# A change to a kernel

A Trainium2 kernel in Tile. Each change is traced through the code before it is run; then its result is given, and at the end why.

## The inputs

The reference program's inputs, by name, type and shape:

~~~text
L0_attn_x: float32 [4, 512, 256]
L0_attn_Wq_down: float32 [256, 48]
L0_attn_q_norm_w: float32 [48]
L0_attn_Wq_up: float32 [48, 2048]
L0_attn_Wq_rope: float32 [256, 1024]
L0_attn_Wkv_down: float32 [256, 64]
L0_attn_kv_norm_w: float32 [64]
L0_attn_Wk_up: float32 [64, 2048]
L0_attn_Wv_up: float32 [64, 2048]
L0_attn_Wk_rope: float32 [256, 1024]
L0_attn_Wout: float32 [2048, 256]
L0_ffn_gate_w: float32 [16, 256]
L0_ffn_W1: float32 [16, 176, 256]
L0_ffn_W2: float32 [16, 256, 176]
L0_ffn_W3: float32 [16, 176, 256]
L0_ffn_Ws1: float32 [352, 256]
L0_ffn_Ws2: float32 [256, 352]
L0_ffn_Ws3: float32 [352, 256]
L0_c: float32 [4, 256]
L0_wmod: float32 [256, 1536]
~~~

## The kernel

This version passes the check below.

~~~python
from collections import deque
from contextlib import ExitStack
from itertools import chain
import numpy as np
import concourse.bass as bass
import concourse.tile as tile
from concourse import mybir
from concourse.bass import ts
from concourse.masks import make_identity
from concourse._compat import with_exitstack
F32 = mybir.dt.float32
I32 = mybir.dt.int32
AF = mybir.ActivationFunctionType
ALU = mybir.AluOpType
AX = mybir.AxisListType
PSUM = bass.MemoryType.PSUM
DRAM = bass.MemoryType.DRAM
P = 128
B, S, D = 4, 512, 256
NT = S // P
KD = D // P
H, HD, RD = 16, 128, 64
NPAIR = H // 2
DQ, DKV = 48, 64
E, I = 16, 176
NG, TOPG, TOPK = 4, 2, 4
SH = 2 * I
NB = B * NT
T = B * S
I2 = I // 2
NFS = (SH + P - 1) // P
LASTS = SH - (NFS - 1) * P
LAG = 2
CAP = T + P
XS = E * CAP + P
NTILE = (T * TOPK + E * (P - 1)) // P
PARTS = [-((E * (P - 1) - n * S * TOPK) // P) for n in range(2, B)]
FROM = [0] + PARTS + [NTILE]
SURE = (T * TOPK + E * P // 2) // P
NWORD = max(-(-(b - a) // 6) for a, b in zip(FROM, FROM[1:]))
WORD = 6
WE, WX = KD * 2 * I, KD * 2 * I + 2 * D
ROW = D + 2
NOWHERE = 1 << 20
BIG = 2.0**60
TINY = 2.0**-120
LN_EPS = 1e-5
RMS_EPS = 1e-6
ROUTE_STEPS = 3
AHEAD = 2
BESIDE = (5, 14)
PADS = {PARTS[-1] - 7: (0, 1), PARTS[-1] - 5: (2, 3)}
ARRIVE = [8, 9, 10, 11, 0, 1, 2, 3, 12, 13, 14, 15, 4, 5, 6, 7]
LAST = (
    "s2 a8 s2 a9 a10 s2 a11 g0 v1 s2 a12 s2 a13 s2 a14 s2 a15 s3 v2 s3 g3 s3 v4 v5 s3 g6 s3 v7 s3 s3"
)
XT = 6
THETA = 10000.0
SCALE = (HD + RD) ** -0.5
SWAP = [i ^ 1 for i in range(32)]
@with_exitstack
def adaln_block(ctx: ExitStack, tc: tile.TileContext, a: dict):
    nc = tc.nc
    const = ctx.enter_context(tc.tile_pool(name="const", bufs=1))
    ident = const.tile([P, P], F32, name="ident")
    make_identity(nc, ident)
    x = const.tile([P, B * NT, D], F32, name="x")
    gw = const.tile([P, KD, E], F32, name="gw")
    tie = const.tile([P, E, E], F32, name="tie")
    tri = const.tile([P, P], F32, name="tri")
    ones = const.tile([P, P], F32, name="ones")
    kth = const.tile([P, TOPK, E], F32, name="kth")
    first = const.tile([P, E], F32, name="first")
    number = const.tile([P, 1], F32, name="number")
    dest = const.tile([P, NB, TOPK, 2], I32, name="dest")
    modT = const.tile([P, 4, B], F32, name="modT")
    run = const.tile([P, E], F32, name="run")
    half = const.tile([P, 2 * NT], F32, name="half")
    nc.vector.memset(half, -0.5)
    dram = ctx.enter_context(tc.tile_pool(name="dram", bufs=1, space=DRAM))
    xs = dram.tile([XS, ROW], F32, name="xs")
    ys = dram.tile([T * TOPK, D], F32, name="ys")
    modd = dram.tile([B, 4, D], F32, name="modd")
    h2d = dram.tile([B, P, KD, S], F32, name="h2d")
    tabs = [dram.tile([1, FROM[i + 1] - FROM[i]], I32, name=f"tab{i}") for i in range(B - 1)]
    used = dram.tile([1, E], I32, name="used")
    rdd = dram.tile([B * NPAIR, 2 * NT, P], F32, name="rdd")
    fill = const.tile([P, ROW], F32, name="fill")
    taken = const.tile([P, E], F32, name="taken")
    psum = ctx.enter_context(tc.tile_pool(name="psum", bufs=2, space=PSUM))
    one = ctx.enter_context(tc.tile_pool(name="one", bufs=1))
    mx = ctx.enter_context(tc.tile_pool(name="mx", bufs=XT))
    w = one.tile([P, E, WX], F32, name="w")
    room_left = [w.rearrange("p e n -> p (e n)")]
    def inside(*shape):
        n = int(np.prod(shape))
        at = room_left[0].shape[1] - n
        v = room_left[0][:, at:]
        room_left[0] = room_left[0][:, 0:at]
        dims = "abc"[: len(shape)]
        return v.rearrange(f"p ({' '.join(dims)}) -> p {' '.join(dims)}", **{k: m for k, m in zip(dims[1:], shape[1:])})
    packs = const.tile([P, NWORD], F32, name="packs")
    count = const.tile([1, 1], I32, name="count")
    words = [const.tile([1, NWORD], I32, name=f"words{i}") for i in range(B - 1)]
    x_dram = a["x"].rearrange("b (t p) d -> p (b t) d", p=P)
    out_dram = a["out"].rearrange("b (t p) d -> p (b t) d", p=P)
    def rsqrt(out, var, n):
        nc.gpsimd.tensor_tensor(out, var, half[:, 0:n], ALU.pow)
    def norm(pool, b, name, tag, out):
        late = name == f"f{B - 1}"
        st = pool.tile([P, NT, 6], F32, tag="st", name=f"st_{name}")
        mv = pool.tile([P, NT, 2], F32, tag="mv", name=f"mv_{name}")
        for t in range(NT):
            nc.vector.bn_stats(st[:, t, :], x[:, b * NT + t, :])
            nc.vector.bn_aggr(mv[:, t, :], st[:, t, :])
            yield
        ve = pool.tile([P, NT], F32, tag="ve", name=f"ve_{name}")
        nc.vector.tensor_scalar(ve, mv[:, :, 1], LN_EPS, None, ALU.add)
        rs = pool.tile([P, NT], F32, tag="rs", name=f"rs_{name}")
        rsqrt(rs, ve, NT)
        nb = pool.tile([P, NT], F32, tag="nb", name=f"nb_{name}")
        xn = pool.tile([P, NT, D], F32, tag=tag, name=f"xn_{name}")
        out.append(xn)
        for _ in range(3 if late else 1):
            yield LAG
        nc.vector.scalar_tensor_tensor(nb, mv[:, :, 0], -1.0, rs, ALU.mult, ALU.mult)
        yield
        for t in range(NT):
            nc.scalar.activation(
                xn[:, t, :], x[:, b * NT + t, :], AF.Identity, bias=nb[:, t : t + 1], scale=rs[:, t : t + 1]
            )
            if t % 2 or late:
                yield
    rows = {}
    steps = {kind: deque() for kind in ("down", "route", "rows")}
    def spread(b):
        rows[b] = one.tile([P, 3, D], F32, tag="rows", name=f"rows_{b}")
        nc.sync.dma_start(rows[b], modd[b : b + 1, 0:3, :].to_broadcast([P, 3, D]))
    rows4 = [one.tile([P, 2 * ROW], F32, name=f"rows4_{i}") for i in range(4)]
    def spare(i, *shape):
        dims = "abc"[: len(shape)]
        return rows4[i][:, 0 : int(np.prod(shape))].rearrange(
            f"p ({' '.join(dims)}) -> p {' '.join(dims)}", **{k: n for k, n in zip(dims[1:], shape[1:])}
        )
    def rank(name, s, n, out):
        r = one.tile([P, NT, n], F32, tag="rk", name=f"rk_{name}")
        out.append(r)
        step = min(NT, 2 * E * E // n**2)
        for t in range(0, NT, step):
            shape = [P, step, n, n]
            sj = s[:, t : t + step].unsqueeze(2).to_broadcast(shape)
            si = s[:, t : t + step].unsqueeze(3).to_broadcast(shape)
            gr = spare(2, *shape[1:])
            nc.vector.tensor_tensor(gr, sj, si, ALU.subtract)
            if n > NG:
                yield
            nc.vector.tensor_tensor(
                gr, gr, tie[:, 0:n, 0:n].unsqueeze(1).to_broadcast(shape), ALU.is_gt
            )
            if n > NG:
                yield
            nc.vector.tensor_reduce(r[:, t : t + step], gr, AX.X, ALU.add)
            yield
    def scatter(row, to, b):
        i = nc.gpsimd.indirect_dma_start(
            out=xs[:, :], out_offset=bass.IndirectOffsetOnAxis(ap=to, axis=0),
            in_=row, in_offset=None, bounds_check=XS - 1, oob_is_err=False,
        )
        tc.declare_no_dep(i.ins, group="scatter", reason="each row is written once")
        tc.add_to_no_dep_group("scatter", i.ins)
        tc.declare_no_dep(i.ins, group="pad", reason="those rows are no token's")
        if b > 1:
            tc.declare_no_dep(i.ins, group=f"part{b - 2}", reason="those tiles hold tokens of batches before")
            tc.add_to_no_dep_group(f"batch{b}", i.ins)
    def route(b):
        xn = []
        yield from norm(one, b, f"f{b}", f"xn{b % 2}", xn)
        xn = xn[0]
        h2T = one.tile([P, KD, S], F32, tag="h2T", name=f"h2T_{b}")
        engine = nc.gpsimd if b < B - 1 else nc.vector
        for t in range(NT):
            engine.tensor_tensor(xn[:, t, :], xn[:, t, :], rows[b][:, 2, :], ALU.mult)
            engine.tensor_tensor(xn[:, t, :], xn[:, t, :], rows[b][:, 1, :], ALU.add)
            yield LAG if t == NT - 1 else 0
        for k in range(KD):
            pt = psum.tile([P, S], F32, tag="st", bufs=4, name=f"pf_{b}_{k}")
            for t in range(NT):
                nc.tensor.transpose(pt[:, ts(t, P)], xn[:, t, ts(k, P)], ident)
            yield
            nc.scalar.copy(h2T[:, k, :], pt)
            yield LAG * k
        nc.scalar.dma_start(h2d[b], h2T)
        pg = psum.tile([P, NT, E], F32, tag="st", bufs=4, name=f"pgate_{b}")
        for t in range(NT):
            for k in range(KD):
                nc.tensor.matmul(
                    pg[:, t, :], h2T[:, k, ts(t, P)], gw[:, k, :],
                    start=(k == 0), stop=(k == KD - 1),
                )
        yield
        s = one.tile([P, NT, E], F32, tag="s", name=f"s_{b}")
        if b < B - 1:
            nc.scalar.activation(s, pg, AF.Exp, scale=-1.0)
            yield
            nc.vector.tensor_scalar(s, s, 1.0, 1.0 / BIG, ALU.add, ALU.mult)
            nc.vector.reciprocal(s, s)
        else:
            nc.scalar.activation(s, pg, AF.Sigmoid)
            yield
            nc.vector.tensor_scalar(s, s, BIG, None, ALU.mult)
        gs = one.tile([P, NT, NG], F32, tag="gs", name=f"gs_{b}")
        nc.vector.tensor_reduce(gs, s.rearrange("p t (g e) -> p t g e", g=NG), AX.X, ALU.max)
        gm = []
        yield from rank(f"g{b}", gs, NG, gm)
        gm = gm[0]
        nc.vector.tensor_scalar(gm, gm, float(TOPG), None, ALU.is_lt)
        ms = one.tile([P, NT, E], F32, tag="ms", name=f"ms_{b}")
        nc.vector.tensor_tensor(
            ms.rearrange("p t (g e) -> p t g e", g=NG),
            s.rearrange("p t (g e) -> p t g e", g=NG),
            gm.unsqueeze(3).to_broadcast([P, NT, NG, E // NG]), ALU.mult,
        )
        r = []
        yield from rank(f"e{b}", ms, E, r)
        r = r[0]
        sel = one.tile([P, NT, E], F32, tag="sel", name=f"sel_{b}")
        nc.vector.tensor_scalar(sel, r, float(TOPK), None, ALU.is_lt)
        yield LAG
        pp = psum.tile([P, NT, E], F32, tag="st", bufs=4, name=f"ppos_{b}")
        nc.tensor.matmul(pp, tri, sel, start=True, stop=False)
        nc.tensor.matmul(
            pp, ones, run.unsqueeze(1).to_broadcast([P, NT, E]), start=False, stop=False
        )
        for t in range(NT - 1):
            nc.tensor.matmul(
                pp[:, t + 1 :, :], ones, sel[:, t, :].unsqueeze(1).to_broadcast([P, NT - 1 - t, E]),
                start=False, stop=(t == NT - 2),
            )
        yield
        sums = one.tile([P, E], F32, tag="sums", name=f"sums_{b}")
        nc.vector.tensor_reduce(sums, sel.rearrange("p t e -> p e t"), AX.X, ALU.add)
        nc.vector.tensor_tensor(run, run, sums, ALU.add)
        if b:
            yield
            yield from schedule(b - 1)
        yield
        sv = one.tile([P, NT, 2, E], F32, tag="sv", name=f"sv_{b}")
        nc.vector.tensor_tensor(
            sv[:, :, 0, :], pp, first.unsqueeze(1).to_broadcast([P, NT, E]), ALU.add
        )
        nc.vector.tensor_tensor(sel, sel, s, ALU.mult)
        tot = one.tile([P, NT], F32, tag="tot", name=f"tot_{b}")
        nc.vector.tensor_reduce(tot, sel, AX.X, ALU.add)
        rt = one.tile([P, NT], F32, tag="rt", name=f"rt_{b}")
        nc.vector.reciprocal(rt, tot)
        nc.vector.tensor_tensor(
            sv[:, :, 1, :], sel, rt.unsqueeze(2).to_broadcast([P, NT, E]), ALU.mult
        )
        yield
        shape = [P, NT, TOPK, E]
        eq = spare(3, *shape[1:])
        nc.vector.tensor_tensor(
            eq, r.unsqueeze(2).to_broadcast(shape), kth.unsqueeze(1).to_broadcast(shape),
            ALU.is_equal,
        )
        yield
        sw = one.tile([P, NT, TOPK], F32, tag="sw", name=f"sw_{b}")
        to = dest[:, b * NT : (b + 1) * NT]
        for i in range(2):
            m = spare(2, *shape[1:])
            nc.vector.tensor_tensor(
                m, eq, sv[:, :, i, :].unsqueeze(2).to_broadcast(shape), ALU.mult
            )
            nc.vector.tensor_reduce(
                (sw, to[:, :, :, 0].bitcast(F32))[i], m, AX.X, ALU.add
            )
            yield
        si = one.tile([P, NT, TOPK], I32, tag="si", name=f"si_{b}", bufs=2)
        nc.vector.tensor_copy(si, sw)
        yield
        steps["rows"].append(to_slots(b, xn, si, to))
    def to_slots(b, xn, si, to):
        filled = []
        for n in range(NT * TOPK // 2):
            t, k2 = divmod(2 * n, TOPK)
            if b < B - 1:
                h = spare(2 * (t % 2) + k2 // 2, 2, ROW)
            else:
                h = late_rows[t][:, k2 : k2 + 2, :]
            nc.scalar.copy(h[:, :, 0:D], xn[:, t, :].unsqueeze(1).to_broadcast([P, 2, D]))
            nc.gpsimd.tensor_copy(h[:, :, D:].bitcast(I32), to[:, t, k2 : k2 + 2, :])
            yield
            for k in range(2):
                scatter(h[:, k, :], si[:, t, k2 + k : k2 + k + 1], b)
            if b < B - 2 and n % 2:
                yield
    def schedule(part):
        n_tiles = FROM[part + 1] - FROM[part]
        late = part == B - 2
        pn = psum.tile([P, E], F32, tag="st", bufs=4, name=f"pn_{part}")
        nc.tensor.matmul(pn, ones, run, start=True, stop=True)
        yield
        def small(name, w, dt=F32):
            return one.tile([P, w], dt, tag=f"sch_{name}", name=f"{name}_{part}")
        v = nc.vector
        ni = small("ni", E, I32)
        if late:
            ui = small("ui", E, I32)
            v.tensor_tensor(ui, pn, first, ALU.add)
        v.tensor_scalar(ni, pn, float(P - 1) if late else 0.0, None, ALU.add)
        v.tensor_scalar(ni, ni, 7, None, ALU.arith_shift_right)
        n = small("n", E)
        v.tensor_copy(n, ni)
        if part:
            v.tensor_tensor(n, n, taken, ALU.subtract)
        m = one.tile([P, E, E], F32, tag="m", name=f"m_{part}")
        v.scalar_tensor_tensor(m, tie, 0.0, n.unsqueeze(1).to_broadcast([P, E, E]), ALU.is_lt, ALU.mult)
        yield
        starts = small("starts", E)
        v.tensor_reduce(starts, m, AX.X, ALU.add)
        ends = small("ends", E)
        v.tensor_tensor(ends, starts, n, ALU.add)
        done = small("done", E + 1)
        v.memset(done[:, 0:1], 1.0)
        v.tensor_scalar(done[:, 1:], ends, number, None, ALU.is_le)
        er = small("er", 2)
        v.tensor_reduce(er[:, 0:1], done[:, 1:], AX.X, ALU.add)
        yield
        its = small("its", E)
        v.tensor_tensor(its, done[:, 0:E], done[:, 1:], ALU.subtract)
        if not late:
            more = small("more", E)
            v.tensor_scalar(more, starts, -1.0, float(n_tiles), ALU.mult, ALU.add)
            v.tensor_scalar(more, more, 0.0, None, ALU.max)
            v.tensor_tensor(more, more, n, ALU.min)
        if part:
            v.tensor_tensor(starts, starts, taken, ALU.subtract)
        if late:
            v.tensor_copy(count, ends[0:1, E - 1 : E])
        else:
            v.tensor_tensor(taken, taken, more, ALU.add)
        v.tensor_tensor(its, its, starts, ALU.mult)
        past = small("past", 1)
        v.tensor_reduce(past, its, AX.X, ALU.add)
        yield
        v.tensor_tensor(past, number, past, ALU.subtract)
        v.tensor_scalar(past, past, float(P), None, ALU.mult)
        v.scalar_tensor_tensor(er[:, 1:2], er[:, 0:1], float(CAP), past, ALU.mult, ALU.add)
        v.tensor_scalar(er[:, 1:2], er[:, 1:2], float(E * CAP), None, ALU.min)
        v.tensor_scalar(er[:, 0:1], er[:, 0:1], float(E - 1), None, ALU.min)
        ei = small("ei", 1, I32)
        v.tensor_copy(ei, er[:, 1:2])
        yield LAG
        nc.scalar.dma_start(tabs[part].rearrange("o i -> i o"), ei[0:n_tiles, :])
        pw = psum.tile([1, NWORD], F32, tag="st", bufs=4, name=f"pw_{part}")
        nc.tensor.matmul(pw, er[:, 0:1], packs, start=True, stop=True)
        yield
        nc.scalar.copy(words[part], pw)
        if late:
            nc.scalar.dma_start(used, ui[0:1, :])
    def pad(g):
        _, v = nc.values_load_multi_w_load_instructions(
            used[:, ts(g, NT)], engines=[mybir.EngineType.SP], min_val=0, max_val=E * CAP,
            skip_runtime_bounds_check_because="at most T tokens choose an expert",
        )
        for i, r in enumerate(v):
            to = xs[bass.ds(r, P), :]
            to = bass.AP(to.tensor, to.offset, to.ap, dep_tracking_offset=(NT * g + i) * CAP * ROW)
            d = nc.sync.dma_start(to, fill)
            tc.declare_no_dep(d.ins, group="scatter", reason="these rows are no token's")
            for part in range(B - 2):
                tc.declare_no_dep(d.ins, group=f"part{part}", reason="tiles of these parts hold tokens alone")
            tc.add_to_no_dep_group("pad", d.ins)
    found, experts = {}, {}
    def part_of(i):
        return next(k for k in range(B - 1) if i < FROM[k + 1])
    def look_up(i):
        part = part_of(i)
        at = i - FROM[part]
        n = min(AHEAD, FROM[part + 1] - i)
        _, v = nc.values_load_multi_w_load_instructions(
            tabs[part][:, at : at + n],
            engines=[mybir.EngineType.SP], min_val=0, max_val=E * CAP,
            skip_runtime_bounds_check_because="clamped where they are computed",
        )
        for k in range(n):
            found[i + k] = v[k]
    def look_up_experts(part):
        n = FROM[part + 1] - FROM[part]
        _, v = nc.values_load_multi_w_load_instructions(
            words[part][:, 0 : -(-n // WORD)],
            engines=[mybir.EngineType.PE], min_val=0, max_val=E**WORD - 1,
            skip_runtime_bounds_check_because="the experts in them are clamped where they are computed",
        )
        for k in range(n):
            experts[FROM[part] + k] = v[k // WORD] // E ** (k % WORD) % E
    def weights(i):
        if i not in experts:
            look_up_experts(part_of(i))
        e = nc.s_assert_within(experts.pop(i), 0, E - 1, skip_runtime_bounds_check_because="a remainder")
        return w[:, bass.ds(e, 1), :].rearrange("p o n -> p (o n)")
    def load(i):
        if i not in found:
            look_up(i)
        xt = mx.tile([P, ROW], F32, tag="xt", name=f"xt_{i}")
        part = part_of(i)
        d = nc.sync.dma_start(xt, xs[bass.ds(found.pop(i), P), :])
        if part < B - 2:
            for b in range(part + 2, B):
                tc.declare_no_dep(d.ins, group=f"batch{b}", reason="tiles of this part hold no rows of that batch")
            tc.declare_no_dep(d.ins, group="pad", reason="tiles of this part hold tokens alone")
            for k in range(part, B - 2):
                tc.add_to_no_dep_group(f"part{k}", d.ins)
        return xt
    def load_weights(n):
        for e in range(weights_in[0], weights_in[0] + n):
            nc.sync.dma_start(w[:, e, 0:WE], a["we"][e])
            nc.sync.dma_start(w[0:I2, e, WE:], a["wl"][e])
        weights_in[0] += n
    weights_in = [0]
    order = ExitStack()
    order.enter_context(
        tc.manual_schedule(engines={getattr(mybir.EngineType, e) for e in ("PE", "DVE", "Activation", "SP")})
    )
    with ExitStack() as actx:
        aw = actx.enter_context(tc.tile_pool(name="aw", bufs=1))
        big = actx.enter_context(tc.tile_pool(name="big", bufs=2))
        tmp = actx.enter_context(tc.tile_pool(name="tmp", bufs=2))
        kb, qb = [None, None], [None, None]
        for i in (1, 0):
            kb[i], qb[i] = inside(2, S), inside(2, S)
        t1, t2 = inside(S), inside(S)
        t0, t3 = [{which: inside(S) for which in "kq"} for _ in range(2)]
        hT, cqT = [None, None], [None, None]
        hT[1], cqT[1] = inside(KD, S), inside(S)
        rope = inside(2, S)
        wp = inside(NPAIR, (2 * KD + 1) * P)
        wqr, wkr = [wp[:, :, i * KD * P : (i + 1) * KD * P] for i in range(2)]
        wqk = wp[:, :, 2 * KD * P :]
        hT[0], cqT[0] = inside(KD, S), inside(S)
        ckT = inside(S)
        cq = inside(NT, P)
        wdown = inside(KD, DKV + DQ)
        qn = aw.tile([DQ, 1], F32, name="qn")
        kvn = aw.tile([P, 1], F32, name="kvn")
        cT = aw.tile([P, KD, B], F32, name="cT")
        sc = aw.tile([P, KD, B], F32, name="sc")
        wvo = aw.tile([P, NPAIR, D], F32, name="wvo")
        wm = a["wmod"].rearrange("(k p) n -> p k n", p=P)
        room = tmp.tile([P, 4, KD, 2 * D], F32, tag="et", name="room", bufs=1)
        wmod = [room[:, i] for i in range(3)]
        wk = room[:, 3].rearrange("p k n -> p (k n)").rearrange("p (h r) -> p h r", r=DKV)
        wq = one.tile([P, H, DQ], F32, tag="h2T", name="wq")
        wv = [spare(i, H // 2, DKV) for i in range(2)]
        wo = tmp.tile([P, H, D], F32, tag="a", name="wo")
        nc.sync.dma_start(cT, a["cT"].rearrange("(k p) b -> p k b", p=P))
        nc.sync.dma_start(x[:, 0:NT, :], x_dram[:, 0:NT, :])
        nc.sync.dma_start(wmod[0], wm[:, :, 0 : 2 * D])
        nc.sync.dma_start(wdown, a["wdown"].rearrange("(k p) n -> p k n", p=P))
        nc.sync.dma_start(kvn, a["kvn"])
        nc.sync.dma_start(qn, a["qn"])
        for k in range(KD):
            nc.sync.dma_start(wqr[:, :, ts(k, P)], a["wqr"][ts(k, P), :].rearrange("p (j c) -> p j c", c=P))
        nc.sync.dma_start(wq, a["wqT"].rearrange("(h p) r -> p h r", p=P))
        nc.sync.dma_start(wk, a["wkT"].rearrange("(h p) r -> p h r", p=P))
        nc.sync.dma_start(rope, a["rope"])
        for k in range(KD):
            nc.sync.dma_start(wkr[:, :, ts(k, P)], a["wkr"][ts(k, P), :].rearrange("p (j c) -> p j c", c=P))
        wvT = a["wvT"].rearrange("(h p) r -> p h r", p=P)
        for i in range(2):
            nc.sync.dma_start(wv[i], wvT[:, ts(i, H // 2), :])
        nc.sync.dma_start(wo, a["wo"].rearrange("(h p) d -> p h d", p=P))
        nc.vector.memset(run, 0.0)
        nc.vector.memset(taken, 0.0)
        nc.gpsimd.memset(wqk, 0.0)
        nc.gpsimd.memset(cq, 0.0)
        def rest():
            for i in range(2):
                nc.sync.dma_start(wmod[1 + i], wm[:, :, (2 + 2 * i) * D : (4 + 2 * i) * D])
            for b in range(1, B):
                nc.sync.dma_start(x[:, ts(b, NT), :], x_dram[:, ts(b, NT), :])
            nc.sync.dma_start(gw, a["gw"].rearrange("(k p) n -> p k n", p=P))
            for t, n in ((tie, "tie"), (tri, "tri"), (ones, "ones"), (kth, "kth"), (first, "first"), (number, "number"), (dest, "dest"), (packs, "packs")):
                nc.sync.dma_start(t, a[n])
        def modulate():
            nc.scalar.activation(sc, cT, AF.Silu)
            pm = psum.tile([P, 4, B], F32, tag="st", bufs=4, name="pm")
            for m in range(4):
                for k in range(KD):
                    nc.tensor.matmul(
                        pm[:, m, :], wmod[0][:, k, ts(m, P)], sc[:, k, :],
                        start=(k == 0), stop=(k == KD - 1),
                    )
            yield
            nc.vector.tensor_copy(modT[:, 0:2, :], pm[:, 0:2, :])
            nc.vector.tensor_scalar(modT[:, 2:4, :], pm[:, 2:4, :], 1.0, None, ALU.add)
        def absorb():
            made = []
            for g in range(2):
                pq = psum.tile([DQ, NPAIR, DKV], F32, tag="st", bufs=4, name=f"pwqk_{g}")
                for i in range(NPAIR):
                    nc.tensor.matmul(
                        pq[:, i, :], wq[:, g * NPAIR + i, :], wk[:, g * NPAIR + i, :],
                        start=True, stop=True,
                    )
                made.append(pq)
            yield
            for g, pq in enumerate(made):
                nc.vector.tensor_scalar(
                    wqk[0:DQ, ts(g, NPAIR // 2), :].rearrange("p j (i r) -> p j i r", i=2),
                    pq.rearrange("p (j i) r -> p j i r", i=2), qn, SCALE, ALU.mult, ALU.mult,
                )
        def gates():
            for g in range(NPAIR // 2):
                pv = psum.tile([P, 2, D], F32, tag="st", bufs=4, name=f"pwvo_{g}")
                for i in range(2):
                    for s in range(2):
                        h = 4 * g + 2 * i + s
                        nc.tensor.matmul(
                            pv[s * 64 : (s + 1) * 64, i, :], wv[h // NPAIR][:, h % NPAIR, :], wo[:, h, :], start=True, stop=True,
                        )
                yield
                nc.vector.tensor_scalar(wvo[:, ts(g, 2), :], pv, kvn, None, ALU.mult)
            mod = one.tile([B, 4, D], F32, tag="h2T", name="mod")
            for i in range(2):
                pg = psum.tile([B, 2, D], F32, tag="st", bufs=4, name=f"pg_{i}")
                for k in range(KD):
                    nc.tensor.matmul(
                        pg.rearrange("b i d -> b (i d)"), sc[:, k, :], wmod[1 + i][:, k, :],
                        start=(k == 0), stop=(k == KD - 1),
                    )
                yield
                nc.vector.tensor_copy(mod[:, 2 * i : 2 * i + 2, :], pg)
            nc.vector.tensor_scalar(mod[:, 2], mod[:, 2], 1.0, None, ALU.add)
            for i in (0, 3):
                yield
                g = mod[:, i]
                sign = tmp.tile([B, D], F32, tag="sign", name=f"sign_{i}", bufs=1)
                nc.vector.tensor_scalar(sign, g, 0.0, 2.0, ALU.is_ge, ALU.mult)
                nc.vector.tensor_scalar(sign, sign, -1.0, None, ALU.add)
                nc.vector.tensor_tensor(g, g, sign, ALU.mult)
                nc.vector.scalar_tensor_tensor(g, g, 0.25, sign, ALU.max, ALU.mult)
            nc.sync.dma_start(modd, mod)
            nc.sync.dma_start(fill, a["fill"])
            nc.sync.dma_start(xs[E * CAP : XS, :], fill)
        st = {}
        def down(b):
            hT_b = hT[b % 2]
            d = st[b] = dict(hT=hT_b, qb={}, ctxT={})
            xn = []
            yield from norm(one, b, f"a{b}", "h2T" if b else "xn0", xn)
            xn = xn[0]
            yield LAG
            for k in range(KD):
                pt = psum.tile([P, S], F32, tag="st", bufs=4, name=f"pt_{b}_{k}")
                for t in range(NT):
                    nc.tensor.transpose(pt[:, ts(t, P)], xn[:, t, ts(k, P)], ident)
                yield
                nc.scalar.activation(
                    hT_b[:, k, :], pt, AF.Identity, bias=modT[:, k, b : b + 1], scale=modT[:, 2 + k, b : b + 1]
                )
            yield LAG
            pd = psum.tile([P, NT, DKV + DQ], F32, tag="st", bufs=4, name=f"pd_{b}")
            for t in range(NT):
                for k in range(KD):
                    nc.tensor.matmul(
                        pd[:, t, :], hT_b[:, k, ts(t, P)], wdown[:, k, :],
                        start=(k == 0), stop=(k == KD - 1),
                    )
            yield
            cr = one.tile([P, NT, DKV + DQ], F32, tag="cr", name=f"cr_{b}")
            nc.scalar.copy(cr, pd)
            yield
            sq = spare(3, NT, DKV + DQ)
            nc.vector.tensor_tensor(sq, cr, cr, ALU.mult)
            yield
            ss = one.tile([P, 2, NT], F32, tag="ss", name=f"ss_{b}")
            nc.vector.tensor_reduce(ss[:, 0, :], sq[:, :, 0:DKV], AX.X, ALU.add)
            nc.vector.tensor_reduce(ss[:, 1, :], sq[:, :, DKV:], AX.X, ALU.add)
            yield
            nc.vector.tensor_scalar(ss[:, 0, :], ss[:, 0, :], 1.0 / DKV, RMS_EPS, ALU.mult, ALU.add)
            nc.vector.tensor_scalar(ss[:, 1, :], ss[:, 1, :], 1.0 / DQ, RMS_EPS, ALU.mult, ALU.add)
            rr = one.tile([P, 2, NT], F32, tag="rr", name=f"rr_{b}")
            rsqrt(rr.rearrange("p c t -> p (c t)"), ss.rearrange("p c t -> p (c t)"), 2 * NT)
            yield LAG
            ckv = d["ckv"] = big.tile([P, NT, 2, DKV], F32, tag="ckv", name=f"ckv_{b}")
            shape = [P, NT, 2, DKV]
            nc.vector.tensor_tensor(
                ckv, cr[:, :, 0:DKV].unsqueeze(2).to_broadcast(shape),
                rr[:, 0, :].unsqueeze(2).unsqueeze(3).to_broadcast(shape), ALU.mult,
            )
            yield
            nc.vector.tensor_tensor(
                cq[:, :, 0:DQ], cr[:, :, DKV:], rr[:, 1, :].unsqueeze(2).to_broadcast([P, NT, DQ]), ALU.mult
            )
            yield LAG
            pk = psum.tile([P, S], F32, tag="st", bufs=4, name=f"pk_{b}")
            for t in range(NT):
                nc.tensor.transpose(pk[:, ts(t, P)], ckv[:, t].rearrange("p i r -> p (i r)"), ident)
            yield
            nc.scalar.activation(ckT, pk, AF.Copy, scale=kvn)
            pc = psum.tile([P, S], F32, tag="st", bufs=4, name=f"pc_{b}")
            for t in range(NT):
                nc.tensor.transpose(pc[:, ts(t, P)], cq[:, t, :], ident)
            yield
            d["cqT"] = cqT[b % 2]
            nc.scalar.copy(d["cqT"], pc)
        def keys(i, engine=nc.gpsimd):
            for s in range(2):
                r = slice(s * 64, s * 64 + 64)
                if engine is nc.scalar:
                    nc.scalar.copy(kb[i][r, s, :], ckT[r, :])
                else:
                    engine.tensor_copy(kb[i][r, s, :], ckT[r, :])
        def turned(b, j, which):
            d = st[b]
            if which == "q":
                d["qb"][j] = qb[j % 2]
            w_j, dst = (wqr, d["qb"][j]) if which == "q" else (wkr, kb[j % 2])
            pp = psum.tile([P, S], F32, tag="proj", name=f"pp{which}_{b}_{j}")
            for k in range(KD):
                nc.tensor.matmul(
                    pp, w_j[:, j, ts(k, P)], d["hT"][:, k, :], start=(k == 0), stop=(k == KD - 1)
                )
            scale = SCALE if which == "q" else 1.0
            nc.scalar.activation(t0[which], pp, AF.Copy, scale=scale)
            def after():
                nc.gpsimd.tensor_tensor(t1, t0[which], rope[:, 0, :], ALU.mult)
                nc.vector.scalar_tensor_tensor(t2, pp, scale, rope[:, 1, :], ALU.mult, ALU.mult)
                nc.vector.stream_shuffle(t3[which], t2, SWAP)
                engine = nc.vector if (b, j) == (0, 0) else nc.gpsimd
                engine.tensor_tensor(dst[64:128, 0, :], t1[64:128, :], t3[which][64:128, :], ALU.add)
                nc.gpsimd.tensor_tensor(dst[0:64, 1, :], t1[0:64, :], t3[which][0:64, :], ALU.add)
            return after
        def absorbed(b, j):
            d = st[b]
            q = d["qb"][j]
            pa = psum.tile([P, S], F32, tag="proj", name=f"pa_{b}_{j}")
            nc.tensor.matmul(pa, wqk[:, j, :], d["cqT"], start=True, stop=True)
            nc.scalar.copy(q[0:64, 0, :], pa[0:64, :])
            nc.scalar.copy(q[64:128, 1, :], pa[64:128, :])
        def score(b, j, slot):
            s, t = divmod(slot, NT)
            pc = psum.tile([P, S], F32, tag="st", bufs=4, name=f"psc_{b}_{j}_{slot}")
            nc.tensor.matmul(
                pc, st[b]["qb"][j][:, s, ts(t, P)], kb[j % 2][:, s, :], start=True, stop=True
            )
            return pc
        def soft(g, slot, pc):
            nm = tmp.tile([P, 1], F32, tag="nm", name=f"nm_{g}_{slot}", bufs=4)
            nc.vector.tensor_reduce(nm, pc, AX.X, ALU.max, negate=True)
            if slot == 0:
                den[g] = tmp.tile([P, 2 * NT], F32, tag="den", name=f"den_{g}", bufs=2)
                at[g] = tmp.tile([P, NT, 2, NT, NT, 32], F32, tag="a", name=f"a_{g}")
            if g < TURNS:
                e = tmp.tile([P, S], F32, tag="e", name=f"e_{g}_{slot}", bufs=4)
            else:
                e = at[g].rearrange("p l s h t j -> p (l s h t j)")[:, ts(slot, S)]
            nc.scalar.activation(e, pc, AF.Exp, bias=nm, accum_out=den[g][:, slot : slot + 1])
            es[g, slot] = e
            def after():
                s, t = divmod(slot, NT)
                if g >= TURNS:
                    rd = tmp.tile([P, 1], F32, tag="rd1", name=f"rd_{g}_{slot}", bufs=4)
                    nc.vector.reciprocal(rd, den[g][:, slot : slot + 1])
                    nc.vector.tensor_scalar(e, e, rd, None, ALU.mult)
                    return
                nc.vector.transpose(
                    at[g][:, :, s, :, t, :].rearrange("p l h j -> p h l j"),
                    e.rearrange("p (h l j) -> p h l j", l=NT, j=32),
                )
                if slot == 2 * NT - 1:
                    move(g)
            return after
        def move(g):
            rd = tmp.tile([P, 2 * NT], F32, tag="rd", name=f"rd_{g}", bufs=2)
            nc.vector.reciprocal(rd, den[g])
            rds[g] = rd
            et[g] = tmp.tile([P, NT, 2, NT, P], F32, tag="et", name=f"et_{g}", bufs=1)
            for q in range(NT):
                for l in range(NT):
                    nc.sync.dma_start(
                        et[g][ts(l, 32), q].rearrange("p s h n -> p (s h n)"),
                        at[g][ts(q, 32), l].rearrange("p s h t j -> p (s h t j)"),
                    )
        def everywhere(g):
            pr = psum.tile([2 * NT, P], F32, tag="st", bufs=4, name=f"prd_{g}")
            nc.tensor.transpose(pr, rds[g], ident)
            rdT = tmp.tile([2 * NT, P], F32, tag="rdT", name=f"rdT_{g}", bufs=1)
            rdb[g] = tmp.tile([P, S], F32, tag="rdb", name=f"rdb_{g}", bufs=1)
            def after():
                nc.scalar.copy(rdT, pr)
                nc.sync.dma_start(rdd[g], rdT)
                for s in range(2):
                    nc.sync.dma_start(
                        rdb[g][ts(s, 64), :],
                        rdd[g, ts(s, NT), :].rearrange("t p -> (t p)").unsqueeze(0).to_broadcast([64, S]),
                    )
            return after
        def flip(g, s, k, vector):
            pt = psum.tile([P, S], F32, tag="st", bufs=4, name=f"ptr_{g}_{s}_{k}")
            for t in range(NT):
                nc.tensor.transpose(pt[:, ts(t, P)], es[g, s * NT + t][:, ts(k, P)], ident)
            if (s, k) == (0, 0):
                et[g] = tmp.tile([P, NT, 2, NT, P], F32, tag="et", name=f"et_{g}", bufs=1)
            out = et[g][:, :, s, k, :].rearrange("p q (t j) -> p q t j", j=32)
            pt = pt.rearrange("p (t q j) -> p q t j", q=NT, j=32)
            if vector:
                nc.vector.tensor_copy(out, pt)
            else:
                nc.scalar.copy(out, pt)
        def values(g):
            b, j = pairs[g]
            d = st[b]
            cx = psum.tile([P, S], F32, tag="proj", name=f"cx_{g}")
            for k in range(NT):
                for s in range(2):
                    nc.tensor.matmul(
                        cx[s * 64 : s * 64 + 64, :].rearrange("p (q n) -> p q n", q=NT),
                        d["ckv"][:, k, 0, :], et[g][:, :, s, k, :],
                        start=(k == 0), stop=(k == NT - 1),
                    )
            def after():
                ctxT = d["ctxT"][j] = big.tile([P, S], F32, tag="ctxT", name=f"ctxT_{g}")
                out = ctxT.rearrange("p (t q j) -> p q t j", q=NT, j=32)
                v = cx.rearrange("p (q t j) -> p q t j", q=NT, j=32)
                if g >= TURNS:
                    nc.vector.tensor_copy(out, v)
                else:
                    nc.vector.tensor_tensor(
                        out, v, rdb[g].rearrange("p (t q j) -> p q t j", q=NT, j=32), ALU.mult
                    )
            return after
        def project(g, t):
            b, j = pairs[g]
            d = st[b]
            if (j, t) == (0, 0):
                d["po"] = [
                    psum.tile([P, 2, D], F32, tag=f"po{t2}", bufs=1, name=f"po_{b}_{t2}")
                    for t2 in range(NT // 2)
                ]
            t2 = t // 2
            nc.tensor.matmul(
                d["po"][t2][:, t % 2, :], d["ctxT"][j][:, ts(t, P)], wvo[:, j, :],
                start=(j == 0 and t % 2 == 0), stop=(j == NPAIR - 1 and t % 2 == 1),
            )
            if j == NPAIR - 1 and t % 2:
                o = tmp.tile([P, 2, D], F32, tag="e", name=f"o_{b}_{t2}", bufs=4)
                nc.vector.tensor_tensor(
                    o, d["po"][t2], rows[b][:, 0, :].unsqueeze(1).to_broadcast([P, 2, D]), ALU.mult
                )
                xb = x[:, b * NT + 2 * t2 : b * NT + 2 * t2 + 2, :]
                nc.gpsimd.tensor_tensor(xb, xb, o, ALU.add)
        loaded = {}
        ready = dict.fromkeys(steps, 0)
        def step(kind, now, early=0):
            q = steps[kind]
            while q:
                if now + early < ready[kind]:
                    return False
                try:
                    ready[kind] = now + 1 + (next(q[0]) or 0)
                    return True
                except StopIteration:
                    ready[kind] = now
                    q.popleft()
            return False
        def step_all(kind):
            while steps[kind]:
                step(kind, 1 << 20)
                ready[kind] = 0
        first_down, modulated = down(0), modulate()
        next(modulated)
        for _ in range(10):
            next(first_down)
        next(modulated, None)
        for _ in range(4):
            next(first_down)
        turned_q = turned(0, 0, "q")
        for _ in range(3):
            next(first_down)
        turned_q()
        absorbing = absorb()
        next(absorbing)
        turned_k = turned(0, 0, "k")
        for _ in first_down:
            pass
        next(absorbing, None)
        turned_k()
        keys(0, nc.scalar)
        absorbed(0, 0)
        rest()
        steps["route"].append(gates())
        pairs = [(b, j) for b in range(B) for j in range(NPAIR)]
        LASTP = len(pairs) - 1
        TURNS = LASTP - 1
        flips = [(s, k) for k in range(NT) for s in range(2)]
        den, at, es, et, rds, rdb = {}, {}, {}, {}, {}, {}
        then_do = []
        ahead = None
        for g, (b, j) in enumerate(pairs):
            then = pairs[g + 1] if g < LASTP else None
            for slot in range(2 * NT):
                if (j, slot) == (2 if b == 0 else 0, 0) and b + 1 < B:
                    steps["down"].append(down(b + 1))
                if (j, slot) == (2, 0) and b:
                    steps["route"].append(route(b - 1))
                if (j, slot) == (6, 0):
                    spread(b)
                todo, then_do = then_do, []
                pc = ahead or score(b, j, slot)
                ahead = None
                turn = soft(g, slot, pc)
                for f in todo:
                    f()
                then_do.append(turn)
                if slot == 0 and g > 1:
                    ahead = score(b, j, 1)
                    then_do.append(values(g - 2))
                if slot == 1:
                    if j == 0:
                        keys(1)
                    if j == NPAIR - 1 and then:
                        keys(0)
                if then is not None:
                    if slot == 1:
                        then_do.insert(0, turned(*then, "k"))
                    if slot == 2:
                        then_do.insert(0, turned(*then, "q"))
                    if slot == 3:
                        absorbed(*then)
                if g == LASTP and slot:
                    then_do.append(lambda sk=flips[slot - 1]: flip(g - 1, *sk, sk[0] == 1))
                if slot == 2 and g and g <= TURNS:
                    then_do.append(everywhere(g - 1))
                if slot >= NT and g > 1:
                    project(g - 2, slot - NT)
                now = 2 * NT * g + slot
                step("down", now)
                if slot > 4 if g < LASTP else slot:
                    step("rows", now)
                step("route", now)
                if slot in (5, 7) or b == 0 and slot % 2:
                    step("route", now, early=1)
                if b == B - 1 and slot == (4 if g < LASTP else 1):
                    load_weights((1, 1, 1, 1, 1, 2, 3, 4)[j])
                if slot in (5, 6) and LASTP - 4 < g < LASTP - 1:
                    i = 2 * (g - LASTP + 3) + slot - 5
                    loaded[i] = load(i)
            if j == NPAIR - 2:
                step_all("down")
        load_weights(E - weights_in[0])
        for f in then_do:
            f()
        look_up_experts(0)
        flip(LASTP - 1, *flips[-1], True)
        values(LASTP - 1)()
        for n, (s, k) in enumerate(flips):
            flip(LASTP, s, k, s == 1)
            if n % 2:
                project(LASTP - 1, k)
                step("rows", 1 << 20)
        values(LASTP)()
        for t in range(NT):
            project(LASTP, t)
    mt = ctx.enter_context(tc.tile_pool(name="mt", bufs=2, side="right", reuse_waits="tile"))
    def turn(xt, i):
        px = psum.tile([P, KD, P], F32, tag="st", bufs=4, name=f"px_{i}")
        for k in range(KD):
            nc.tensor.transpose(px[:, k, :], xt[:, ts(k, P)], ident)
        xT = mt.tile([P, KD, P], F32, tag="xT", name=f"xT_{i}", bufs=3)
        nc.vector.tensor_copy(xT, px)
        return xT
    def hidden(i, xT, we):
        ph = psum.tile([P, 2 * I], F32, tag="proj", name=f"ph_{i}")
        for k in range(KD):
            nc.tensor.matmul(
                ph, xT[:, k, :], we[:, k * 2 * I : (k + 1) * 2 * I],
                start=(k == 0), stop=(k == KD - 1),
            )
        g = mt.tile([P, I], F32, tag="g", name=f"g_{i}")
        nc.scalar.activation(g, ph[:, 0:I], AF.Silu)
        nc.vector.tensor_tensor(g, g, ph[:, I:], ALU.mult)
        return g
    def back(i, g):
        pg = psum.tile([I2, 2, P], F32, tag="st", bufs=4, name=f"pgT_{i}")
        for f in range(2):
            nc.tensor.transpose(pg[:, f, :], g[:, ts(f, I2)], ident)
        gT = mt.tile([I2, 2, P], F32, tag="gT", name=f"gT_{i}")
        nc.scalar.copy(gT, pg)
        return gT
    def output(i, gT, xt, we):
        py = psum.tile([P, D], F32, tag=f"po{i % 2}", bufs=1, name=f"py_{i}")
        for f in range(2):
            nc.tensor.matmul(
                py, gT[:, f, :], we[0:I2, WE + f * D : WE + (f + 1) * D], start=(f == 0), stop=(f == 1)
            )
        y = mt.tile([P, D], F32, tag="y", name=f"y_{i}", bufs=9)
        nc.scalar.activation(y, py, AF.Copy, scale=xt[:, D : D + 1])
        s = nc.gpsimd.indirect_dma_start(
            out=ys[:, :],
            out_offset=bass.IndirectOffsetOnAxis(ap=xt[:, D + 1 : D + 2].bitcast(I32), axis=0),
            in_=y, in_offset=None, bounds_check=T * TOPK - 1, oob_is_err=False,
        )
        tc.declare_no_dep(s.ins, group="out", reason="each row is written once")
        tc.add_to_no_dep_group("out", s.ins)
    def load_h2(b):
        h2T.append(mt.tile([P, KD, S], F32, tag="sh", name=f"h2_{b}", bufs=3))
        nc.sync.dma_start(h2T[b], h2d[b])
    def shared(b):
        gs = []
        for f in range(NFS):
            m = P if f < NFS - 1 else LASTS
            p = [psum.tile([P, S], F32, tag=("st", "proj")[i], bufs=(4, 2)[i], name=f"ps{i}_{b}_{f}") for i in range(2)]
            for i in range(2):
                for k in range(KD):
                    nc.tensor.matmul(
                        p[i][0:m, :], ws13[:, k, i * SH + f * P : i * SH + f * P + m], h2T[b][:, k, :],
                        start=(k == 0), stop=(k == KD - 1),
                    )
            g = mt.tile([P, S], F32, tag="sg", name=f"sg_{b}_{f}", bufs=6)
            nc.scalar.activation(g[0:m, :], p[0][0:m, :], AF.Silu)
            nc.vector.tensor_tensor(g[0:m, :], g[0:m, :], p[1][0:m, :], ALU.mult)
            gs.append(g)
            yield
        for t in range(NT):
            pz = psum.tile([P, D], F32, tag="st", bufs=4, name=f"pz_{b}_{t}")
            y = yts.get(b * NT + t)
            for f in range(NFS):
                m = P if f < NFS - 1 else LASTS
                nc.tensor.matmul(
                    pz, gs[f][0:m, ts(t, P)], ws2[0:m, f, :], start=(f == 0), stop=(f == NFS - 1 and y is None)
                )
            if y is not None:
                nc.tensor.matmul(pz, ident, y[:, 0, :], start=False, stop=True)
            z = mt.tile([P, D], F32, tag="z", name=f"z_{b}_{t}", bufs=3)
            nc.vector.tensor_tensor(z, pz, gb[:, b, :], ALU.mult)
            nc.vector.tensor_tensor(x[:, b * NT + t, :], x[:, b * NT + t, :], z, ALU.add)
            if y is not None:
                nc.sync.dma_start(out_dram[:, b * NT + t, :], x[:, b * NT + t, :])
            yield
    def add_up(t, engine):
        y = yts[t]
        engine.tensor_tensor(y[:, 0:2, :], y[:, 0:2, :], y[:, 2:4, :], ALU.add)
        engine.tensor_tensor(y[:, 0, :], y[:, 0, :], y[:, 1, :], ALU.add)
    def finish(t, engine):
        add_up(t, engine)
        y = yts[t]
        engine.tensor_tensor(y[:, 0, :], y[:, 0, :], gb[:, t // NT, :], ALU.mult)
        engine.tensor_tensor(x[:, t, :], x[:, t, :], y[:, 0, :], ALU.add)
        nc.sync.dma_start(out_dram[:, t, :], x[:, t, :])
    yts = {}
    ws13 = mt.tile([P, KD, 2 * SH], F32, name="ws13", bufs=1)
    ws2 = mt.tile([P, NFS, D], F32, name="ws2", bufs=1)
    gb = mt.tile([P, B, D], F32, name="gb", bufs=1)
    h2T = []
    late_rows = [mt.tile([P, TOPK, ROW], F32, tag=f"h{t}", name=f"hl_{t}", bufs=1) for t in range(NT)]
    ws13_in = a["ws13"].rearrange("(k p) n -> p k n", p=P)
    needs = [
        lambda: nc.sync.dma_start(ws13[:, 0, :], ws13_in[:, 0, :]),
        lambda: nc.sync.dma_start(ws13[:, 1, :], ws13_in[:, 1, :]),
        lambda: nc.sync.dma_start(
            ws2[:, 0 : NFS - 1, :], a["ws2"][0 : (NFS - 1) * P, :].rearrange("(f p) d -> p f d", p=P)
        ),
        lambda: nc.sync.dma_start(ws2[0:LASTS, NFS - 1, :], a["ws2"][(NFS - 1) * P : SH, :]),
        lambda: nc.sync.dma_start(gb, modd[:, 3, :].unsqueeze(0).to_broadcast([P, B, D])),
        lambda: load_h2(0),
        lambda: load_h2(1),
    ]
    needs = {BESIDE[0] + n: f for n, f in enumerate(needs)}
    needs[NTILE - 30] = lambda: load_h2(2)
    needs[NTILE - 20] = lambda: load_h2(3)
    last = chain(*steps["route"], route(B - 1))
    beside = chain(shared(0), shared(1))
    def tiles(begin, end):
        turned, chosen, g = {}, {}, {}
        for i in range(begin - 2, end):
            if i + 2 < end:
                if i + 2 not in loaded:
                    loaded[i + 2] = load(i + 2)
                turned[i + 2] = turn(loaded[i + 2], i + 2)
            if i >= begin:
                gT = back(i, g.pop(i))
            if begin <= i + 1 < end:
                chosen[i + 1] = weights(i + 1)
                g[i + 1] = hidden(i + 1, turned.pop(i + 1), chosen[i + 1])
            if i >= begin:
                output(i, gT, loaded.pop(i), chosen.pop(i))
            yield i
    for i in tiles(0, SURE):
        if i >= 0:
            for _ in range(ROUTE_STEPS):
                if next(last, None):
                    break
            if steps["rows"] and next(steps["rows"][0], "end") == "end":
                steps["rows"].popleft()
        for n in PADS.get(i, ()):
            pad(n)
        if i >= BESIDE[1]:
            next(beside, None)
        if i in needs:
            needs[i]()
        if i == SURE - 12:
            full = nc.values_load(
                count, min_val=0, max_val=NTILE, skip_runtime_bounds_check_because="the experts fill no more"
            )
    with tc.If(full > SURE - FROM[-2]):
        for _ in tiles(SURE, NTILE):
            pass
    for n, t in enumerate(ARRIVE):
        yts[t] = w.rearrange("p e n -> p (e n)")[:, n * TOPK * D : (n + 1) * TOPK * D].rearrange("p (k d) -> p k d", k=TOPK)
        nc.sync.dma_start(
            yts[t], ys[t * P * TOPK : (t + 1) * P * TOPK, :].rearrange("(p k) d -> p k d", k=TOPK)
        )
    more = {b: shared(b) for b in (2, 3)}
    for what in LAST.split():
        kind, n = what[0], int(what[1:])
        if kind == "s":
            next(more[n])
        elif kind == "a":
            add_up(n, nc.vector)
        else:
            finish(n, {"v": nc.vector, "g": nc.gpsimd}[kind])
    order.close()
def _rope_tables():
    f32 = np.float32
    freqs = f32(1.0) / f32(THETA) ** (np.arange(0, RD, 2, dtype=f32) / f32(RD))
    ang = np.outer(np.arange(S, dtype=f32), freqs.astype(f32)).astype(f32).astype(np.float64)
    cos = np.repeat(np.cos(ang).T, 2, axis=0)
    sin = np.repeat(np.sin(ang).T, 2, axis=0)
    sin[1::2] *= -1.0
    both = np.stack([np.tile(cos, (2, 1)), np.tile(sin, (2, 1))], axis=1)
    return np.ascontiguousarray(both.astype(f32))
def kernel(**inputs):
    import concourse.bacc as bacc
    from concourse.bass_utils import run_bass_kernel_spmd
    v = {k: np.asarray(t) for k, t in inputs.items()}
    def swap_pairs(w):
        return w.reshape(D, NPAIR, 2, RD)[:, :, ::-1].reshape(D, H * RD)
    w13 = np.concatenate([v["L0_ffn_W1"], v["L0_ffn_W3"]], axis=1).transpose(0, 2, 1)
    w2 = v["L0_ffn_W2"].transpose(0, 2, 1)
    packs = np.zeros((P, NWORD), np.float32)
    for i in range(min(P, WORD * NWORD)):
        packs[i, i // WORD] = E ** (i % WORD)
    fill = np.zeros((P, ROW), np.float32)
    fill[:, D + 1] = np.full(P, NOWHERE, np.int32).view(np.float32)
    token = np.arange(T, dtype=np.int32).reshape(NB, P).T
    arrays = {
        "x": v["L0_attn_x"],
        "cT": v["L0_c"].T,
        "wmod": v["L0_wmod"],
        "wdown": np.concatenate([v["L0_attn_Wkv_down"], v["L0_attn_Wq_down"]], axis=1),
        "qn": v["L0_attn_q_norm_w"].reshape(DQ, 1),
        "kvn": np.tile(v["L0_attn_kv_norm_w"], 2).reshape(P, 1),
        "wqr": swap_pairs(v["L0_attn_Wq_rope"]),
        "wkr": swap_pairs(v["L0_attn_Wk_rope"]),
        "wqT": v["L0_attn_Wq_up"].T,
        "wkT": v["L0_attn_Wk_up"].T,
        "wvT": v["L0_attn_Wv_up"].T,
        "wo": v["L0_attn_Wout"],
        "gw": v["L0_ffn_gate_w"].T,
        "ws13": np.concatenate([v["L0_ffn_Ws1"], v["L0_ffn_Ws3"]]).T,
        "ws2": v["L0_ffn_Ws2"].T,
        "we": np.concatenate([w13[:, :P], w13[:, P:]], axis=2),
        "wl": np.concatenate([w2[:, :I2], w2[:, I2:]], axis=2),
        "packs": packs,
        "rope": _rope_tables(),
        "tie": np.broadcast_to(np.tril(np.full((E, E), -TINY, np.float32), -1), (P, E, E)),
        "tri": np.triu(np.ones((P, P), np.float32), 1),
        "ones": np.ones((P, P), np.float32),
        "kth": np.broadcast_to(np.arange(TOPK, dtype=np.float32)[:, None], (P, TOPK, E)),
        "first": np.broadcast_to(np.arange(E, dtype=np.float32) * CAP, (P, E)),
        "number": np.arange(P, dtype=np.float32).reshape(P, 1),
        "dest": np.stack([np.zeros((P, NB, TOPK), np.int32), token[:, :, None] * TOPK + np.arange(TOPK, dtype=np.int32)], axis=3),
        "fill": fill,
    }
    arrays = {k: np.ascontiguousarray(t) for k, t in arrays.items()}
    nc = bacc.Bacc("TRN2", target_bir_lowering=False, num_devices=1)
    aps = {
        k: nc.dram_tensor(f"in_{k}", t.shape, mybir.dt.from_np(t.dtype), kind="ExternalInput").ap()
        for k, t in arrays.items()
    }
    aps["out"] = nc.dram_tensor("out_x", (B, S, D), F32, kind="ExternalOutput").ap()
    with tile.TileContext(nc) as tc:
        adaln_block(tc, aps)
    r = run_bass_kernel_spmd(nc, [{f"in_{k}": t for k, t in arrays.items()}], core_ids=[0])
    return r.results[0]["out_x"]
~~~

## The check

Each version is built for the chip and then run in the instruction-level simulator with its race detector on. The run must end, and the outputs must be finite and agree with the reference within bounds. A version can fail by a data race, a semaphore race, a deadlock, NaN or inf, wrong values, a read of memory that it has not written, or a refusal by the build. The simulator fills memory that was never written with NaN and refuses most reads of bytes that still belong to an earlier tile. Tile gives a tile its slot at its first write; tiles of one tag take their slots in the order in which the code first writes them, while other ready work may be reordered; a deadlock over slots is found when the kernel is built. The race detector takes semaphore waits and drains, with what follows from them, as order. Queue order serves between TensorE's matmuls and transposes, except in the row-tile case below; on another engine it does not order a compute instruction's write after an earlier compute instruction's read, whatever the distance. It also counts as data races, when nothing orders them, two engines on one PSUM bank and 32-partition quadrant, reads included; two matmuls from different row tiles of one tiling mode into one bank and quadrant; and two Pool instructions in which different Q7 cores both read or both write the same 16 partitions, the cores being counted from each operand's start partition. A wait on an engine's compute instruction covers its earlier compute instructions. Most reads of SBUF or PSUM bytes last written under another tensor's name are refused, padding included.

## Change 1, to the kernel above

~~~diff
--- before.py
+++ after.py
@@ -900,7 +900,7 @@
         s = nc.gpsimd.indirect_dma_start(
             out=ys[:, :],
             out_offset=bass.IndirectOffsetOnAxis(ap=xt[:, D + 1 : D + 2].bitcast(I32), axis=0),
-            in_=y, in_offset=None, bounds_check=T * TOPK - 1, oob_is_err=False,
+            in_=y, in_offset=None, bounds_check=T * TOPK - 1, oob_is_err=False, compute_op=ALU.add,
         )
         tc.declare_no_dep(s.ins, group="out", reason="each row is written once")
         tc.add_to_no_dep_group("out", s.ins)
~~~

### Trace

1. The diff has one hunk, in `output(i, gT, xt, we)`. The indirect scatter of `y` into `ys` gains `compute_op=ALU.add`. It touches the DRAM tile `ys` ([T * TOPK, D] = [8192, 256] F32), the source tile `y` (tag "y", bufs=9) and the offsets in `xt[:, D + 1 : D + 2]`. No pool tag, shape, index, PSUM bank or slot count changes.

2. What does the write become? Before, each row of `y` replaced row `to` of `ys`. Now the DMA reads row `to`, adds `y` and writes the sum. The Trainium skill's DMA page says that an accumulating DMA reads its destination and writes it later. So the old bytes of `ys` become an input.

3. Is the new operand legal? The DMA page ties per-element accumulation to SWDGE, issued from GpSimd, and this call is `nc.gpsimd.indirect_dma_start`. Source and destination are both F32, so there is no cast. The same page speaks of indirect scatters with accumulate-add as something the hardware runs. ALU.add is among the DMA's add/max/min operations. Nothing here calls for a refusal by the build.

4. Who writes `ys` before the first scatter? The allocation is `ys = dram.tile([T * TOPK, D], F32, name="ys")`. The uses of `ys` are: that allocation, `out=ys[:, :]` in `output`, and `yts[t], ys[t * P * TOPK : ...]` in the final loads. There is no memset and no DMA of zeros into `ys`. The startup writes `xs[E * CAP : XS, :]` from `fill`, and that is `xs`, a different tile. `fill` goes also to `xs` in `pad`. So no line initialises `ys`.

5. First trip by hand: `tiles(0, SURE)` begins with i = -2, and `output(0, ...)` runs at i = 0. Tile 0 holds rows of an expert whose tokens come from batches 0 and 1. `xt` column D+1 holds `dest[...,1]` = token * 4 + k, below 8192, so the rows are in bounds. The DMA reads up to 128 rows of `ys`, all of them never written. The simulator fills such memory with NaN. NaN + y = NaN, if the read is allowed to go on.

6. Middle trip: could a row have been written earlier by another scatter? Each (token, k) has one destination, token * TOPK + k, and one slot in `xs`. The reason given is "each row is written once". So for every real row the addend meets the original NaN, never a value. Pad rows carry NOWHERE = 1 << 20, above T * TOPK - 1 = 8191, and with `oob_is_err=False` are dropped. The tiles at or beyond `SURE` are under `tc.If(full > SURE - FROM[-2])` and behave alike.

7. Does the accumulation open a race? Scatters are put in the no-dep group "out", so their order is not enforced. The skill warns that an accumulate beside another access of the same bytes loses writes. Real rows are disjoint among tiles, and within one DMA the indices are unique, so actual bytes do not overlap. Could the detector take the whole `ys[:, :]` as read and written by each scatter? The passing scatters already wrote with the same whole-tensor pattern while undeclared in order, and the writes passed by the rows actually touched; a read of the same rows adds no new rows. Whether the detector widens the read side is not shown by a printed line. The read of row r and the write of row r belong to one instruction.

8. Does Tile add a wait for the new read? The declaration covers `s.ins` against the group "out", so a read-after-write edge on `ys` between scatters is covered too. Should an edge remain, it points to an earlier scatter in program order and only delays. The `y` ring of 9 and the `xt` ring of 6 are released at completion, and no scatter waits on a later instruction. No deadlock follows.

9. What form does the failure take? Two candidates stand: the simulator refuses the read as unwritten, or NaN flows onward. The check says that memory never written is filled with NaN, and it speaks of refusal for bytes belonging to an earlier tile or another tensor's name, though it also lists a read of memory that the version has not written as a failure. `ys` is its own DRAM tile in a pool of bufs=1, with one tile per name, so no earlier tile had its bytes. The read then likely returns NaN rather than being refused. NaN passes to `yts[t]`, `add_up`, then `x` and `out_dram`, so the outputs are not finite.

10. Weighing: the fault holds on every schedule, since every row of `ys` starts unwritten and each is accumulated once. NaN appears at the first scatter, on the way to the output. The next likely label is a read of unwritten memory, which is the same cause; a race from the accumulate's read side ranks below both. The forecast is failure by NaN.

Verdict before the run: it produces NaN or inf (chance of passing: 3 in 100).

### Result

The version produced NaN or inf.

~~~text
NonfiniteError: ys_79 has 131072 nan elements, 100%
~~~

## Trying a fix

Steps 4, 5 and 9 found this fault. `ys_79` is the DRAM tile `ys`; 131072 is P * TOPK * D = 128 * 4 * 256, the 512 rows one final `yts[t]` load reads. Every row needs zeros before its first accumulation; `fill[:, 0:D]` holds them.

~~~diff
--- before.py
+++ after.py
@@ -544,4 +544,6 @@
             nc.sync.dma_start(fill, a["fill"])
             nc.sync.dma_start(xs[E * CAP : XS, :], fill)
+            for t in range(NB * TOPK):
+                nc.sync.dma_start(ys[ts(t, P), :], fill[:, 0:D])
         st = {}
         def down(b):
~~~

NB * TOPK = 64 copies of 128 rows cover all 8192 rows with zeros, so each accumulation yields y. `fill` carries NOWHERE only in column D + 1, which is left out. No tile or space is added. The copies stay outside group "out", so Tile should order them before the scatters. The remaining risks are a dependence lost among undeclared scatters, or the detector taking the accumulating scatters' whole-tensor pattern as racing reads. Chance of passing: 84 in 100.

The patched version passed the check.

The run confirms that zeroing all 8192 rows before the scatters ends the NaN and that the accumulating scatters pass the race detector; the patched version was not run on a chip. The patch cures the fault and keeps `compute_op=ALU.add`. It adds 64 copies on the SP queue, and the scatters have to wait for them. No other destination of an accumulating DMA is printed.

## Why change 1 failed

The rule comes from the DMA page of the Trainium skill: an accumulating DMA reads its destination and writes it later, so the destination's old bytes are an input. Before the change the scatter overwrote each token row, and what `ys` had held never counted. On a chip the addend would be whatever HBM held, giving wrong sums unless it was zero (not run).

The trace in hindsight. Step 4 decided the case: no line initialises `ys`. Step 6 completed it by ruling out an earlier scatter that could have replaced the NaN. Step 9 chose between a refusal and a flow of NaN. The message names `ys`, and its count matches a final load, so the NaN likely went through the scatters and was reported at that load. The further path in step 9, through `yts[t]` and `add_up` to `x` and `out_dram`, is not shown by the run: the error names `ys` and not an output. Step 7 left the detector's view of the accumulate's read side open. The patched version keeps that read and passes, so on the simulated input the scatters raise no race among themselves. The legality argued in step 3 is borne out as far as the build and the simulator go.

To carry over. When a plain DMA write becomes an accumulating one, find the line that initialises the destination before the first accumulate; a DRAM tile whose rows are each written once may have none, because plain writes did not need it.
